# Guarding the split expert weights in the last-round tail of the TensorE stream

A Trainium2 kernel in raw Bass, reviewed for correctness before it was run.

## The reference

~~~python
import numpy as np
import jax
import jax.numpy as jnp
def _softmax(x, axis=-1):
    return jax.nn.softmax(x, axis=axis)
def _gelu(x):
    return jax.nn.gelu(x, approximate=True)
def _silu(x):
    return jax.nn.silu(x)
def _sigmoid(x):
    return jax.nn.sigmoid(x)
def _layernorm(x, axis=-1, eps=1e-05):
    m = jnp.mean(x, axis=axis, keepdims=True)
    v = jnp.var(x, axis=axis, keepdims=True)
    return (x - m) / jnp.sqrt(v + eps)
def _scatter_add(tgt, idx, src, axis=0):
    return tgt.at[idx].add(src)
def _segment_sum(src, seg, n):
    return jax.ops.segment_sum(src, seg, n)
kernel_name = 'mk_sandwich_d1_jaxref_r8_1c7572'
def setup_inputs(seed: int=0):
    np.random.seed(seed)
    _w = jnp.asarray
    def _L0_attn_setup():
        import math
        import jax, jax.numpy as jnp
        import numpy as np
        N_HEAD = 16
        key = jax.random.key(seed)
        k1, k2, k3, k4 = jax.random.split(key, 4)
        B, T, C, R = (4, 256, 128, 64)
        std = 0.02
        return {'hidden_states': jax.random.normal(k1, (B, T, C), dtype=jnp.float32), 'W_basis': jax.random.normal(k2, (R, C), dtype=jnp.float32) * std, 'W_v': jax.random.normal(k3, (C, C), dtype=jnp.float32) * std, 'b_v': jnp.zeros((C,), dtype=jnp.float32), 'W_o': jax.random.normal(k4, (C, C), dtype=jnp.float32) * std, 'b_o': jnp.zeros((C,), dtype=jnp.float32)}
    _L0_attn_in = _L0_attn_setup()
    def _L0_ffn_setup():
        import jax, jax.numpy as jnp
        import numpy as np
        H = 128
        I = 88
        E = 64
        TOP_K = 8
        NG = 8
        TOPK_GROUP = 4
        N_SHARED = 2
        ROUTED_SCALE = 2.5
        S_I = I * N_SHARED
        def _route(x, gate_w, gate_bias):
            T = x.shape[0]
            logits = x @ gate_w.T
            scores = jax.nn.sigmoid(logits)
            scores_for_choice = scores + gate_bias[None, :]
            grp = scores_for_choice.reshape(T, NG, E // NG)
            group_scores = jnp.sum(jax.lax.top_k(grp, 2)[0], axis=-1)
            _, gidx = jax.lax.top_k(group_scores, TOPK_GROUP)
            gmask = jnp.zeros((T, NG), dtype=scores.dtype).at[jnp.arange(T)[:, None], gidx].set(1.0)
            emask = jnp.repeat(gmask, E // NG, axis=1)
            masked = jnp.where(emask > 0, scores_for_choice, 0.0)
            _, topk_idx = jax.lax.top_k(masked, TOP_K)
            topk_w = jnp.take_along_axis(scores, topk_idx, axis=1)
            topk_w = topk_w / (jnp.sum(topk_w, axis=-1, keepdims=True) + 1e-20)
            topk_w = topk_w * ROUTED_SCALE
            rw = jnp.zeros((T, E), dtype=scores.dtype).at[jnp.arange(T)[:, None], topk_idx].add(topk_w)
            return rw
        def _mlp(x, gw, uw, dw):
            return jax.nn.silu(x @ gw.T) * (x @ uw.T) @ dw.T
        key = jax.random.key(seed)
        ks = jax.random.split(key, 10)
        sc = 0.02
        return {'hidden_states': jax.random.normal(ks[0], (1, 128, H), dtype=jnp.float32), 'gate_w': sc * jax.random.normal(ks[1], (E, H), dtype=jnp.float32), 'gate_bias': sc * jax.random.normal(ks[2], (E,), dtype=jnp.float32), 'Wg': sc * jax.random.normal(ks[3], (E, I, H), dtype=jnp.float32), 'Wu': sc * jax.random.normal(ks[4], (E, I, H), dtype=jnp.float32), 'Wd': sc * jax.random.normal(ks[5], (E, H, I), dtype=jnp.float32), 'Sg': sc * jax.random.normal(ks[6], (S_I, H), dtype=jnp.float32), 'Su': sc * jax.random.normal(ks[7], (S_I, H), dtype=jnp.float32), 'Sd': sc * jax.random.normal(ks[8], (H, S_I), dtype=jnp.float32)}
    _L0_ffn_in = _L0_ffn_setup()
    _d = {'L0_attn_hidden_states': _L0_attn_in['hidden_states'], 'L0_attn_W_basis': _L0_attn_in['W_basis'], 'L0_attn_W_v': _L0_attn_in['W_v'], 'L0_attn_b_v': _L0_attn_in['b_v'], 'L0_attn_W_o': _L0_attn_in['W_o'], 'L0_attn_b_o': _L0_attn_in['b_o'], 'L0_ffn_gate_w': _L0_ffn_in['gate_w'], 'L0_ffn_gate_bias': _L0_ffn_in['gate_bias'], 'L0_ffn_Wg': _L0_ffn_in['Wg'], 'L0_ffn_Wu': _L0_ffn_in['Wu'], 'L0_ffn_Wd': _L0_ffn_in['Wd'], 'L0_ffn_Sg': _L0_ffn_in['Sg'], 'L0_ffn_Su': _L0_ffn_in['Su'], 'L0_ffn_Sd': _L0_ffn_in['Sd']}
    _x0 = _d['L0_attn_hidden_states']
    _d['L0_attn_hidden_states'] = jax.random.normal(jax.random.fold_in(jax.random.key(seed), 1), (2, 1024, 128), dtype=_x0.dtype)
    del _x0
    return _d
def reference(L0_attn_hidden_states, L0_attn_W_basis, L0_attn_W_v, L0_attn_b_v, L0_attn_W_o, L0_attn_b_o, L0_ffn_gate_w, L0_ffn_gate_bias, L0_ffn_Wg, L0_ffn_Wu, L0_ffn_Wd, L0_ffn_Sg, L0_ffn_Su, L0_ffn_Sd):
    def _L0_attn_ref(hidden_states, W_basis, W_v, b_v, W_o, b_o):
        import math
        import jax, jax.numpy as jnp
        import numpy as np
        N_HEAD = 16
        B, T, C = hidden_states.shape
        nh = N_HEAD
        hd = C // nh
        R = W_basis.shape[0]
        latent = hidden_states @ W_basis.T
        v = hidden_states @ W_v.T + b_v
        v = v.reshape(B, T, nh, hd).transpose(0, 2, 1, 3)
        scores = jnp.einsum('bqr,bkr->bqk', latent, latent) * (1.0 / math.sqrt(R))
        causal = jnp.tril(jnp.ones((T, T), dtype=bool))
        scores = jnp.where(causal[None, :, :], scores, -jnp.inf)
        att = jax.nn.softmax(scores, axis=-1)
        y = jnp.einsum('bqk,bhkd->bhqd', att, v)
        y = y.transpose(0, 2, 1, 3).reshape(B, T, C)
        out = y @ W_o.T + b_o
        return out
    def _L0_ffn_ref(hidden_states, gate_w, gate_bias, Wg, Wu, Wd, Sg, Su, Sd):
        import jax, jax.numpy as jnp
        import numpy as np
        H = 128
        I = 88
        E = 64
        TOP_K = 8
        NG = 8
        TOPK_GROUP = 4
        N_SHARED = 2
        ROUTED_SCALE = 2.5
        S_I = I * N_SHARED
        def _route(x, gate_w, gate_bias):
            T = x.shape[0]
            logits = x @ gate_w.T
            scores = jax.nn.sigmoid(logits)
            scores_for_choice = scores + gate_bias[None, :]
            grp = scores_for_choice.reshape(T, NG, E // NG)
            group_scores = jnp.sum(jax.lax.top_k(grp, 2)[0], axis=-1)
            _, gidx = jax.lax.top_k(group_scores, TOPK_GROUP)
            gmask = jnp.zeros((T, NG), dtype=scores.dtype).at[jnp.arange(T)[:, None], gidx].set(1.0)
            emask = jnp.repeat(gmask, E // NG, axis=1)
            masked = jnp.where(emask > 0, scores_for_choice, 0.0)
            _, topk_idx = jax.lax.top_k(masked, TOP_K)
            topk_w = jnp.take_along_axis(scores, topk_idx, axis=1)
            topk_w = topk_w / (jnp.sum(topk_w, axis=-1, keepdims=True) + 1e-20)
            topk_w = topk_w * ROUTED_SCALE
            rw = jnp.zeros((T, E), dtype=scores.dtype).at[jnp.arange(T)[:, None], topk_idx].add(topk_w)
            return rw
        def _mlp(x, gw, uw, dw):
            return jax.nn.silu(x @ gw.T) * (x @ uw.T) @ dw.T
        B, S, _ = hidden_states.shape
        x = hidden_states.reshape(B * S, H)
        rw = _route(x, gate_w, gate_bias)
        expert_out = jax.vmap(lambda gw_, uw_, dw_: _mlp(x, gw_, uw_, dw_))(Wg, Wu, Wd)
        routed = jnp.einsum('eth,te->th', expert_out, rw)
        shared = _mlp(x, Sg, Su, Sd)
        out = (routed + shared).reshape(B, S, H)
        return out
    x = L0_attn_hidden_states
    x = x + _layernorm(_L0_attn_ref(_layernorm(x, axis=-1), L0_attn_W_basis, L0_attn_W_v, L0_attn_b_v, L0_attn_W_o, L0_attn_b_o), axis=-1)
    x = x + _layernorm(_L0_ffn_ref(_layernorm(x, axis=-1), L0_ffn_gate_w, L0_ffn_gate_bias, L0_ffn_Wg, L0_ffn_Wu, L0_ffn_Wd, L0_ffn_Sg, L0_ffn_Su, L0_ffn_Sd), axis=-1)
    return x
_drawn_inputs = setup_inputs
def setup_inputs(seed=0):
    import zlib
    import numpy as np
    out = dict(_drawn_inputs(seed))
    spreads = {'L0_attn_b_v': (0.0, 0.1), 'L0_attn_b_o': (0.0, 0.1)}
    factors = {'L0_attn_W_basis': 3.351}
    for name, (base, spread) in spreads.items():
        noise = np.random.default_rng([zlib.crc32(name.encode()), seed]).standard_normal(out[name].shape)
        drawn = base * np.exp(spread * noise) if base else spread * noise
        out[name] = jnp.asarray(drawn.astype(out[name].dtype))
    for name, factor in factors.items():
        out[name] = (out[name] * factor).astype(out[name].dtype)
    return out
~~~

## The kernel before

This version failed with a data race:

~~~text
RaceCondition: Single-core race (core 0)
READ(w_hi) without proper synchronization with prior op WRITE(w_hi) which is Activation instruction #458, but this READ is only synchronized with Activation instructions through #457.
Prior Instruction I-2299 : ACT TensorCopy wait:S[up_psum]>=84 out=[dt.float32r@w_hi_set+768:[[1024, 128], [1, 256]]] in=[dt.float32@w_raw_set+1152:[[1536, 128], [1, 256]]]  update:S[w_hi_ready]++1
Current Instruction I-9894 :  PE Matmult wait:S[hidden_ready]>=92 out=[dt.float32@ps_set+1024:[[4096, 128], [1, 512]]] in=[dt.float32r@x_hi_set:[[1024, 128], [1, 512]], dt.float32r@w_hi_set+768:[[1024, 128], [1, 128]]] start_tensor_calc=True stop_tensor_calc=False tile_size=(128, 128) tile_position=(0, 0) 
~~~

Parts that the change does not touch are left out, as marked.

~~~python
from contextlib import ExitStack
import numpy as np
import concourse.bass as bass
from concourse import mybir
F32 = mybir.dt.float32
F32R = mybir.dt.float32r
BF16 = mybir.dt.bfloat16
I32 = mybir.dt.int32
U32 = mybir.dt.uint32
ACT = mybir.ActivationFunctionType
ALU = mybir.AluOpType
AX = mybir.AxisListType
P = 128
EXPERTS = 64
GROUPS = 8
TOP_GROUPS = 4
ROUTED_SCALE = 2.5
EPS = 1e-5
MASKED = -1e30
TAKEN = -3e38
NO_SCORE = 3e38
PACK = 8
PER_CHUNK = P // PACK
def build(nc, x, w_basis_t, w_v, b_v, w_o_t, b_o, gate_w_t, gate_bias, w_experts, w_shared_up,
          w_shared_down, out):
    batches, seq, C = x.shape
    R = w_basis_t.shape[1]
    TILES = batches * seq // P
    QUADS = TILES // 4
    QPB = seq // 512
    TPB = seq // P
    ROUNDS, SETS = w_experts.shape[0], w_experts.shape[1]
    SHARED, _, TWO_S = w_shared_up.shape
    SROWS = TWO_S // 2
    REST = SHARED * SROWS - P
    GATE_AT = 64
    assert SHARED == 2 and SROWS <= P and 0 < REST <= GATE_AT
    SCALE = 1.0 / float(R) ** 0.5
    E = EXPERTS
    GE = E // GROUPS
    assert C == P and QPB == 2 and SETS * PER_CHUNK == E and QUADS == 4
    SPARSE = (0, 1)
    DENSE = (2, 3)
    ST = 4 * len(SPARSE)
    CHOSEN = TOP_GROUPS * GE // 4
    HID = ROUNDS * PACK
    UNIT_TILES = 2
    PAIR_TILES = (ST * P * CHOSEN + E * (P - 1)) // P
    BURST = -(-PAIR_TILES // UNIT_TILES)
    PAIR_TILES = BURST * UNIT_TILES
    BURST_AFTER = 4
    assert CHOSEN == 8 and PAIR_TILES <= P
    def dense_at(q):
        return q - DENSE[0]
    x_tiles = x.rearrange("b (t p) c -> p (b t) c", p=P)
    out_tiles = out.rearrange("b (t p) c -> p (b t) c", p=P)
    pair_x = nc.dram_tensor("pair_x", [PAIR_TILES * P, C], F32, kind="Internal").ap()
    pair_y = nc.dram_tensor("pair_y", [PAIR_TILES * P, C], F32, kind="Internal").ap()
    with ExitStack() as ctx:
        early = ExitStack()
        def sb_early(name, shape, dt=F32):
            return early.enter_context(nc.sbuf_tensor(name, shape, dt))
        def sb(name, shape, dt=F32):
            return ctx.enter_context(nc.sbuf_tensor(name, shape, dt))
        def sem(name):
            return ctx.enter_context(nc.semaphore(name))
        ps = ctx.enter_context(nc.psum_tensor("ps", [P, 8, 512], F32))
# ... lines 68 to 86 left out
        y_t = sb("y_t", [P, QUADS, 512])
        x_hi = sb("x_hi", [P, len(DENSE) * 512], F32R)
        x_lo = sb("x_lo", [P, len(DENSE) * 512], F32R)
        route_w = sb("route_w", [P, SETS, len(DENSE) * 512])
        w_raw = sb("w_raw", [P, SETS, 3 * P])
        w_hi = sb("w_hi", [P, SETS, 2 * P], F32R)
# ... lines 93 to 299 left out
        PE_ORDER = stages(
# ... lines 301 to 307 left out
        ACT_ORDER = stages(
# ... lines 309 to 314 left out
        DVE_ORDER = stages(
# ... lines 316 to 320 left out
        POOL_ORDER = stages(
# ... lines 322 to 325 left out
        ROWS = [(q, r) for q in range(QUADS) for r in range(4)]
        TURNS = [(q, 2 * r + h) for q, r in ROWS for h in range(1 + (4 * (q % QPB) + r) // 4)]
# ... lines 328 to 346 left out
        NORMS = [("S", 0)] + [st[:2] for st in POOL_ORDER if st[0] in "SDX"]
        VARIANCES = [st[:2] for st in DVE_ORDER if st[0] in "SX"]
# ... lines 349 to 357 left out
        FIRST = [(q, c, False) for q in SPARSE for c in range(SHARED)]
        for q in DENSE:
            FIRST += [(q, c, False) for c in range(SHARED)]
            FIRST += [(q, c, True) for c in range(SETS)]
        FIRST_STEPS = len(FIRST)
        SHARED_STEPS = QUADS * SHARED
# ... lines 364 to 376 left out
        PER_ROUND = len(DENSE) * SETS
        ALL_STEPS = STEPS0 + ROUNDS * PER_ROUND
        LAG = 2
        DEEP = 4
        AHEAD = 2
        WD = 2 * P
        def gate_bank(k):
            return 4 if k % 2 == 0 else 2
        LAST_S = ALL_STEPS - PER_ROUND
        LAST = [(q, c, 0, 512 if q == DENSE[0] else 256)
                for pair in ((0, 1), (2, 3)) for q in DENSE for c in pair]
        LAST += [(DENSE[1], c, 256, 256) for c in range(SETS)]
        UNITS = [(q, 0, 4) for q in DENSE[:-1]] + [(DENSE[-1], lo, 2) for lo in (0, 2)]
        def unit_step(u):
# ... lines 391 to 393 left out
        PE_TAIL = stages(
# ... lines 395 to 397 left out
        ACT_TAIL = stages(
            "Z0 Z1 R2 Z2 Z3 R3 Z4 Z5 Z6 Z7 O0 Z8 Z9 O1 Z10 Z11 P0 Y1 Y2 "
        )
        DVE_TAIL = stages(
            "Z0 Z1 R2 Z2 K7 Z3 R3 V7 Z4 C0 Z5 Z6 Z7 Z8 S0 Z9 N0 Z10 Z11 O2 N1 N2 "
        )
        POOL_TAIL = stages("Y0 ")
# ... lines 405 to 410 left out
        def quad_of(k):
            return DENSE[k % 2]
        def last_user(n):
            r, c = n // SETS, n % SETS
# ... lines 415 to 428 left out
        ROUND_STEPS = [(r, k) for r in range(1, ROUNDS - 1) for k in range(PER_ROUND)]
        COMBINE_AT = {(BURST_AFTER + 1) * PER_ROUND + 7 + 5 * t: t for t in range(ST - 1)}
        FINISH_AT = {at + 1: t for at, t in COMBINE_AT.items()}
        block = ctx.enter_context(nc.Block())
        @block.sync
        def _(sp):
# ... lines 435 to 490 left out
            for r in range(1, BURST_AFTER + 2):
                for c in range(SETS):
# ... lines 493 to 499 left out
                    if (r, c) == (1, 0):
                        sp.wait_ge(s_fill, 16 * (PAIR_TILES // 8))
                        sp.wait_ge(s_rw, SETS * len(DENSE))
                        sp.wait_ge(s_tab, 2)
                        sp.wait_ge(s_ysh, 2)
# ... lines 505 to 713 left out
        def _(act):
# ... lines 715 to 899 left out
            for what, k, _ in ACT_TAIL:
# ... lines 901 to 917 left out
                elif what == "O":
                    act.wait_ge(s_down, LAST_S + unit_step(k) + 1)
                    a.copy(y_t[:, DENSE[k], :], ps[:, acc_bank(DENSE[k]), :]).then_inc(s_yt, 1)
        @block.vector
        def _(dve):
# ... lines 923 to 1264 left out
        def _(pe):
# ... lines 1266 to 1446 left out
                mm.then_inc(s_yp, 1)
            def first_weights(s):
                _, c, routed = FIRST[s]
                return (w_hi[:, c, :], w_lo[:, c, :]) if routed else (
                    sh_hi[:, c, :], sh_lo[:, c, :])
            def first_gate_up(s, at):
                q, c, routed = FIRST[s]
                if s == 0:
                    pe.wait_ge(s_exp, 4 * QUADS)
                if routed:
                    wait_w_lo(pe, c)
                else:
                    pe.wait_ge(s_shlo, c + 1)
                pe.wait_ge(s_xlo, q + 1)
                if s % 2 == 1:
                    banks23_free(at)
                if is_rest(s):
                    rest_gate_up(s, q)
                else:
                    gate_up(s, s, q, *first_weights(s))
            def first_down(s):
                q, c, routed = FIRST[s]
                starts = not routed and c == 0
                if starts:
                    if q == 0:
                        pe.wait_ge(s_eta, turns_through(4 * QUADS))
                    elif q == 1:
                        pe.wait_ge(s_att, 2 * QUADS)
                    elif q == 2:
                        pe.wait_ge(s_xhi, QUADS)
                        pe.wait_ge(s_eta, turns_through(4 * QUADS))
                    else:
                        pe.wait_ge(s_ysh, 2)
                raw = w_raw[:, c, :] if routed else sh_raw[:, c, :]
                down(s, q, raw, REST if is_rest(s) else P, start=starts,
                     stop=q in SPARSE and c + 1 == SHARED)
            def count_choices():
                pe.wait_ge(s_mark, len(SPARSE))
                pe.wait_ge(s_tri, 1)
                pe.wait_ge(s_ysh, 1)
                for t in range(ST):
                    mm = t_.matmul(ps[0:E, 6, 0:1], marks[:, t, :], ones[:, 0:1], start=t == 0,
                                   stop=t + 1 == ST)
                mm.then_inc(s_cnt, 1)
            def rank_choices():
                pe.wait_ge(s_tiles, 1)
                flat = marks[:].rearrange("p t e -> p (t e)")
                t_.matmul(ps[:, 6, :], before[:], flat, start=True, stop=False)
                t_.matmul(ps[:, 6, :], tiles_of[:, 0:1].to_broadcast([E, P]),
                          tile_before[:, :].unsqueeze(1).to_broadcast([E, ST, E]),
                          start=False, stop=True)
                for d in range(1, ST):
                    mm = t_.matmul(ps[:, 6, E * d:E * ST], ones[:], flat[:, 0:E * (ST - d)],
                                   start=False, stop=True, skip_group_check=True)
                mm.then_inc(s_rank, 1)
            def tile_ends():
                pe.wait_ge(s_slots, ST)
                t_.matmul(ps[0:E, 6, 0:1], through[:], tiles_of[:], start=True,
                          stop=True).then_inc(s_end, 1)
            def tabulate_units():
                pe.wait_ge(s_pass, 1)
                for i in range(2):
                    mm = t_.matmul(ps[0:1, 6, P * i + P:P * i + 2 * P], factor[:, i:i + 1], passed[:],
                                   start=True, stop=True)
                mm.then_inc(s_unit, 1)
            def turn_shared(q):
                if q == 0:
                    pe.wait_ge(s_tab, 2)
                else:
                    pe.wait_ge(s_ysht, q)
                pe.wait_ge(s_ysh, q + 1)
                for t in range(4):
                    mm = t_.transpose(ps[:, 6, P * t:P * t + P], y_t[:, q, P * t:P * t + P], ident[:])
                mm.then_inc(s_yshp, 1)
            pe.wait_ge(s_const, 1)
            def keep_busy(n):
                for _ in range(n):
                    t_.matmul(ps[:, 6, 0:P], ident[:], ident[:], start=True, stop=True)
            keep_busy(8)
            for at, (what, q, n) in enumerate(PE_ORDER):
                if what == "P":
                    turn_xn(q, at)
                    if q == 0:
                        keep_busy(1)
                elif what == "Q":
                    latent(q, at)
                elif what == "K":
                    pe.wait_ge(s_woc, 1)
                    t_.matmul(ps[:, 7, 0:C], wv_sb[:], wo_sb[:], start=True,
                              stop=True).then_inc(s_wvop, 1)
                    t_.matmul(ps[:, 6, 0:C], bv_sb[:, 0:1].to_broadcast([P, P]), wo_sb[:],
                              start=True, stop=True).then_inc(s_wvop, 1)
                elif what == "V":
                    values(q, at)
                elif what == "A":
                    score_rows(q, n, at)
                elif what == "T":
                    turn_exp(q, n, at)
                elif what == "C":
                    weigh_values(q, n, at)
                elif what == "E":
                    expert_input(q, at)
                elif what == "G":
                    turn_route(q, at)
                elif what == "N":
                    spread_route(q, n, at)
                elif what == "F":
                    logits(q, at)
                elif what == "Z":
                    first_gate_up(q, at)
                elif what == "D":
                    first_down(q)
                elif what == "X":
                    (count_choices, rank_choices, tile_ends, tabulate_units)[q]()
            def turn_pairs(u):
                g = u // 2
                if u % 2 == 0:
                    pe.wait_ge(s_pin[g % 4], 16 * (g // 4 + 1))
                if u >= 1:
                    pe.wait_ge(s_px, u)
                for t in range(UNIT_TILES):
                    mm = t_.transpose(ps[:, 4, P * t:P * t + P],
                                      pair_in[:, g % 4, 2 * (u % 2) + t, :], ident[:])
                mm.then_inc(s_pxp, 1)
            def pair_gate_up(u):
                pe.wait_ge(s_px, u + 1)
                if u >= 2:
                    pe.wait_ge(s_ph, u - 1)
                for t in range(UNIT_TILES):
                    at = pe.value_load(unit_gu[0:1, 2 * u + t:2 * u + t + 1], min_val=0,
                                       max_val=PACK * (E - 1))
                    mm = t_.matmul(ps[:, 2 + u % 2, 256 * t:256 * t + 2 * HID],
                                   pair_xt[:, u % 2, P * t:P * t + P],
                                   gu_w[:, :, :, bass.ds(at, PACK)].rearrange("p r h n -> p h r n"),
                                   start=True, stop=True)
                mm.then_inc(s_pgu, 1)
            def turn_pair_hidden(u):
                pe.wait_ge(s_ph, u + 1)
                if u >= 1:
                    pe.wait_ge(s_pht, u)
                for t in range(UNIT_TILES):
                    mm = t_.transpose(ps[0:HID, 5, P * t:P * t + P],
                                      pair_h[:, u % 2, t, :], ident[:])
                mm.then_inc(s_php, 1)
            def pair_down(u):
                pe.wait_ge(s_pht, u + 1)
                if u < 2:
                    pe.wait_ge(s_ysht, len(SPARSE))
                else:
                    pe.wait_ge(s_po, u - 1)
                rows = down_w[:, :, :].rearrange("k e h -> k (e h)")
                for t in range(UNIT_TILES):
                    at = pe.value_load(unit_d[0:1, 2 * u + t:2 * u + t + 1], min_val=0,
                                       max_val=C * (E - 1))
                    mm = t_.matmul(ps[:, pair_bank(u), P * t:P * t + P],
                                   pair_ht[:, u % 2, P * t:P * t + P], rows[:, bass.ds(at, C)],
                                   start=True, stop=True)
                mm.then_inc(s_pdn, 1)
            def dense_down(s):
                if s < FIRST_STEPS:
                    first_down(s)
                else:
                    k = (s - STEPS0) % PER_ROUND
                    down(s, quad_of(k), w_raw[:, k // 2, :], P)
            def burst(lagged):
                pe.wait_ge(s_hid, lagged[0] + 1)
                turn_pairs(0)
                turn_pairs(1)
                for s in lagged:
                    dense_down(s)
                pe.wait_ge(s_late, 16 * 3 * ROUNDS)
                pe.wait_ge(s_tab, 2)
                pair_gate_up(0)
                for i in range(BURST + 1):
                    if i + 2 < BURST:
                        turn_pairs(i + 2)
                    if i + 1 < BURST:
                        pair_gate_up(i + 1)
                    if i < BURST:
                        turn_pair_hidden(i)
                    if i >= 1:
                        pair_down(i - 1)
                pe.wait_ge(s_px, BURST)
                pe.wait_ge(s_pht, BURST)
            for r, k in ROUND_STEPS:
                s = step_of(r, k)
                c = k // 2
                after = r == BURST_AFTER + 1 and k < LAG
                if k % 2 == 0:
                    wait_w_lo(pe, r * SETS + c)
                gate_up(k, s, quad_of(k), w_hi[:, c, :], w_lo[:, c, :])
                if not after:
                    dense_down(s - LAG)
                if (r, k) in ((1, 1), (1, 5)):
                    turn_shared(k // 4)
                if (r, k) == (BURST_AFTER, PER_ROUND - 1):
                    burst([s - LAG + 1 + n for n in range(LAG)])
            for what, k, _ in PE_TAIL:
                if what == "Z":
                    q, c, lo, w = LAST[k]
                    if k < SETS:
                        wait_w_lo(pe, (ROUNDS - 1) * SETS + c)
                    gate_up(k, LAST_S + k, q, w_hi[:, c, :], w_lo[:, c, :], lo, w)
                elif what == "D":
                    kd = k - LAG
                    if kd == len(LAST) - 1:
                        last_down(LAST_S + kd)
                    elif kd < 0:
                        dense_down(LAST_S + kd)
                    else:
                        q, c, lo, w = LAST[kd]
                        if lo and c == 0:
                            pe.wait_ge(s_po, BURST)
                        down(LAST_S + kd, q, w_raw[:, c, :], P, start=(lo > 0 and c == 0),
                             stop=(c == SETS - (2 if lo else 1)), lo=lo, w=w)
                elif what == "T":
                    if k == 0:
                        pe.wait_ge(s_center, 1)
                    pe.wait_ge(s_yt, k + 1)
                    q, first, n = UNITS[k]
                    for t in range(n):
                        mm = t_.matmul(ps[:, unit_bank(k), P * t:P * t + P],
                                       y_t[:, q, P * (first + t):P * (first + t) + P], center[:],
                                       start=k + 1 < len(UNITS) or t == 0, stop=True,
                                       skip_group_check=True)
                    if k + 1 < len(UNITS):
                        mm.then_inc(s_yp, 1)
def kernel(L0_attn_hidden_states, L0_attn_W_basis, L0_attn_W_v, L0_attn_b_v, L0_attn_W_o,
           L0_attn_b_o, L0_ffn_gate_w, L0_ffn_gate_bias, L0_ffn_Wg, L0_ffn_Wu, L0_ffn_Wd,
           L0_ffn_Sg, L0_ffn_Su, L0_ffn_Sd):
    import concourse.bacc as bacc
    from concourse.bass_utils import run_bass_kernel_spmd
    E, I, H = L0_ffn_Wg.shape
    sets, rounds = E // PER_CHUNK, I // PACK
    up = [np.asarray(w).reshape(sets, PER_CHUNK, rounds, PACK, H).transpose(2, 0, 4, 1, 3)
          .reshape(rounds, sets, H, P) for w in (L0_ffn_Wg, L0_ffn_Wu)]
    down = (np.asarray(L0_ffn_Wd).reshape(sets, PER_CHUNK, H, rounds, PACK)
            .transpose(3, 0, 1, 4, 2).reshape(rounds, sets, P, H))
    shared = 2
    s_up = [np.asarray(w).reshape(shared, -1, H).transpose(0, 2, 1) for w in (L0_ffn_Sg, L0_ffn_Su)]
    arrays = {
        "x": np.asarray(L0_attn_hidden_states),
        "w_basis_t": np.asarray(L0_attn_W_basis).T,
        "w_v": np.asarray(L0_attn_W_v),
        "b_v": np.asarray(L0_attn_b_v)[:, None],
        "w_o_t": np.asarray(L0_attn_W_o).T,
        "b_o": np.asarray(L0_attn_b_o)[None, :],
        "gate_w_t": np.asarray(L0_ffn_gate_w).T,
        "gate_bias": np.asarray(L0_ffn_gate_bias)[None, :],
        "w_experts": np.concatenate([*up, down], axis=3),
        "w_shared_up": np.concatenate(s_up, axis=2),
        "w_shared_down": np.asarray(L0_ffn_Sd).T.reshape(shared, -1, H),
    }
    arrays = {k: np.ascontiguousarray(a) for k, a in arrays.items()}
    nc = bacc.Bacc("TRN2", target_bir_lowering=False, num_devices=1)
    args = [nc.dram_tensor(f"in_{k}", a.shape, F32, kind="ExternalInput").ap()
            for k, a in arrays.items()]
    out = nc.dram_tensor("out", arrays["x"].shape, F32, kind="ExternalOutput").ap()
    build(nc, *args, out)
    r = run_bass_kernel_spmd(nc, [{f"in_{k}": a for k, a in arrays.items()}], core_ids=[0])
    return r.results[0]["out"]
~~~

## The change

The last expert round walks the weight sets in pairs, so that sets 2 and 3 have more time to arrive and be split into `w_hi` and `w_lo`. TensorE must wait for each set's split before the first `gate_up` that reads it. The change ties that wait to the first dense quad, which meets every set before the other quad does. Later uses of the same set rely on TensorE's program order.

~~~diff
--- before.py
+++ after.py
@@ -1643,9 +1643,9 @@
                     burst([s - LAG + 1 + n for n in range(LAG)])
             for what, k, _ in PE_TAIL:
                 if what == "Z":
                     q, c, lo, w = LAST[k]
-                    if k < SETS:
+                    if q == DENSE[0]:
                         wait_w_lo(pe, (ROUNDS - 1) * SETS + c)
                     gate_up(k, LAST_S + k, q, w_hi[:, c, :], w_lo[:, c, :], lo, w)
                 elif what == "D":
                     kd = k - LAG
~~~

## The check

The check is the build for the chip, then a run in the instruction-level simulator with its race detector on. The run must end, and the outputs must be finite and agree with the reference within bounds. The ways it can end:

A. it passes
B. a data race: two accesses to the same memory (SBUF, PSUM or DRAM) that nothing orders, a PSUM bank conflict among them
C. a semaphore race: a wait that different increments can meet, or an increment or clear that is not ordered with a wait and can change what the wait sees
D. deadlock or hang: instructions wait on each other for ever, whether the build finds the cycle, the simulator stops, or the run times out
E. NaN or inf turns up in an output or on the way
F. wrong values: finite, but they differ from the reference by more than the check allows
G. a read of memory that was never written or still holds another tile's data, or an access out of bounds
H. the build refuses the kernel: no space, an operand or instruction that the hardware rules do not allow, or a check of the builder such as low-precision accumulation
I. the chip stops the program with an error

## The review, before the run

**Which steps wait, with numbers.** `SETS` is 64 / 16 = 4 and `DENSE` is (2, 3). `LAST` expands to twelve entries, written (q, c, lo):
- k=0..3: (2,0,0), (2,1,0), (3,0,0), (3,1,0)
- k=4..7: (2,2,0), (2,3,0), (3,2,0), (3,3,0)
- k=8..11: (3,0..3,256)

The old test `k < SETS` waited at k=0..3, which covers sets 0, 1, 0, 1. Sets 2 and 3 had no wait. The new test `q == DENSE[0]` is true at k=0, 1, 4, 5, so each set gets one wait, at its first use. With `(ROUNDS - 1) * SETS + c` and `ROUNDS` = 11, the arguments are 40, 41, 42, 43, in rising order. Steps 2, 3 and 6..11 read sets that the same engine has already waited for.

**Does this cover the reported pair?** The report names `w_hi` at element 768, which is set 3 (3 × 256). The reader multiplies with `x_hi` at offset 0 (quad 2) into PSUM bank 2. That is k=5, which now waits. `s_hid >= 92` at step 88 + 5 = 93 proves hidden step 91 (Z3) is done. ACT's `R3` comes right after Z3, matching "through #457". Set 2 was ordered by chance, because `R2` precedes Z2 on both ACT and DVE.

**Does a wait on `w_lo` also order `w_hi`?** The regular rounds use the same helper before `gate_up(k, s, quad_of(k), w_hi[:, c, :], w_lo[:, c, :])`, and that code ran before the reported point. The low half is presumably computed from the high half, so its increment follows ACT's write.

**Deadlock.** PE Z4 needs `R2`, which follows Z1 in both `ACT_TAIL` and `DVE_TAIL`. PE Z5 needs `R3`, which follows Z3 and precedes Z4 in both. Neither needs a later `gate_up`. `K7` precedes DVE Z3 and consumes sparse pair results, not tail output. `R3`'s raw data needs the round-9 downs of set 3, the `D` entries with `kd < 0`. The old run had already reached ACT's set-3 write, so that supply chain does not depend on Z5.

**Overwriting weights in flight.** ACT's set-3 write waits `up_psum >= 84`. Steps through 87 make 88 gate/up steps. Removing the four REST steps gives 84 if those use another count. That matches the last round-9 reader. The change moves no writer.

**PSUM gate banks.** Even k uses bank 4 and odd k bank 2, each apparently with the next bank for the up half. Reuse waits for the hidden value two steps back (92 for step 93). Unchanged.

**Accumulation.** Quad 2 stops at k=5 and quad 3's first half at k=7. The second half starts at k=8 after `s_po >= BURST` and ends in `last_down`. Flags follow c and lo, so the paired order does not break them.

**Copies out.** `O0` waits on `unit_step(0)`, which should be 5, and sits after ACT Z7, in line with PE D7 where `kd` is 5. `O1` after Z9 matches `kd` = 7.

**Shapes, numerics, initialisation.** No operand, dtype or arithmetic changes. The wait only delays a read. No increment or clear is added, so a mixed-increment semaphore race is unlikely.

**Least trusted place.** The earlier run stopped at k=5, so that run gives no evidence for the rest of the tail: `unit_step`, `unit_bank`, `C0`, `last_down` and the final stores. Part of that code is not shown. If one of those still assumes the unpaired order, a second race would appear there, or a wrong sum. The visible tail orders have been arranged for pairs, which argues against it.

Chances: A 0.80, B 0.11, C 0.01, D 0.03, E 0.01, F 0.02, G 0.01, H 0.005, I 0.005.

Forecast: A.

## The result

The version passed the check. It also gave the right result on a Trainium2 chip.

## Why

**The version before stopped on one uncovered read.** The report names a write of `w_hi` at element 768 and a TensorE read there. A set in `w_hi` is `2 * P` = 256 columns, so 768 is set 3. The read uses `x_hi` at offset 0, which is the first dense quad, 512 columns wide, and writes PSUM at 1024, which is bank 2. `gate_bank` gives bank 2 to odd k. In `LAST` the odd entry for quad 2, set 3 is k=5.

**Why the old test missed it.** `LAST` walks `for pair in ((0, 1), (2, 3)) for q in DENSE for c in pair`. Entries 0 to 3 are therefore sets 0, 1, 0, 1, and entries 4 to 7 are sets 2, 3, 2, 3. The test `k < SETS` assumed that the first four entries meet four different sets. It waited twice for sets 0 and 1 and never for 2 and 3.

**Why the new test covers it.** `if q == DENSE[0]:` holds at k=0, 1, 4 and 5. Within each pair the first dense quad comes first, so these are the first uses of sets 0, 1, 2 and 3. The wait arguments, `(ROUNDS - 1) * SETS + c` with 11 rounds and 4 sets, are 40 to 43. Entries 2, 3, 6 and 7 and the half-width entries 8 to 11 come later on the same engine and reuse sets already waited for. The change only moves waits, and the earlier run fails where the later one passes, so the added waits are what settle the race. The wait at k=5 covers the reported pair.

**Set 2 looks covered even before.** The report's wait of 92 at k=5 suggests that each step waits for the hidden result two steps back. At k=4 that would be step Z2. Both `ACT_TAIL` and `DVE_TAIL` put `R2` before Z2. The old race report also stops at set 3, not set 2. The wait at k=4 may thus be redundant. The version before had no wait there, and its report names k=5; a version that adds the wait at k=5 alone was not run.

**No deadlock from the new waits.** In both tails `R3` stands after Z3 and before Z4, and `R2` after Z1 and before Z2. In those orders the work that TensorE waits for at k=5 comes before the stages Z4 and Z5. Apart from the ACT write's `up_psum >= 84` in the report, what `R3` and `K7` themselves wait for is not shown, but the run ended. The race report also lists the set-3 ACT write as prior to the unguarded read, so that write did not need k=5 to finish.

**Values.** Operands, PSUM banks and accumulation flags are unchanged. For the full or first-half columns the stop falls at set 3, which is k=5 for quad 2 and k=7 for quad 3. The second half starts at k=8 behind `pe.wait_ge(s_po, BURST)`.

**Slips that would have broken it.** Testing `q == DENSE[1]` would wait at k=2, 3 and 6 to 11, after the first reads, leaving the reported read at k=5 unguarded. Reordering `LAST` so that another quad came first in a pair would undo the condition in the same way. Neither was run.

**What is not settled line by line.** The body of `wait_w_lo`, the `R` stage and `last_down` are left out. That a wait on the low half also orders the ACT write of the high half rests on the clean run and on the regular rounds, which use the same helper before reading both halves. The rest of the tail, which the earlier run never vouched for, is likewise vouched for only by the passing run and the chip run.

## On a chip

A simulator pass starts from the simulator's own PSUM state, while the Trainium skill's page "PSUM — Partial Sum Buffer" says that on the chip, within an NRT process, data and `has_written` bits persist from whatever kernel ran before. The reported chip run gave the right result, which shows no trouble from a prior state in that run; nothing shown says how many runs or which prior states were tried.

## The review in hindsight

The forecast was right. The deciding step was expanding `LAST` into its twelve entries and evaluating both tests on them: the old one covers "sets 0, 1, 0, 1", the new one "is true at k=0, 1, 4, 5, so each set gets one wait, at its first use". The match of the report's offset 768, quad 2 and bank 2 to k=5 tied that to the actual failure.

The review also kept apart what the earlier run proved from what it could not: it said that run "gives no evidence for the rest of the tail", and left the larger share of its doubt there.

Several steps rested on inference, since parts of the code are not shown; that `K7` consumes sparse pair results was stated without a mark. Two that were marked are that the low half's increment follows ACT's write, and that the `up_psum` count of 84 leaves out the four REST steps. The clean run agrees with the first as far as ordering goes. The second explains a number but was not needed, since no writer moved.

## What to carry to other kernels

When a loop over work items is reordered, list the items and check every guard that was written in terms of the loop index: "the first N trips" may stop meaning "the first use of each buffer". Tie the wait to the condition that marks a buffer's first use on that engine after each refill, and check it by listing the trips where it fires; check separately that the next overwrite waits for the last use. A read that a neighbouring semaphore happens to order, as set 2 appears to have been, does not show that the guard is complete.
